# A change to a kernel

A Trainium2 kernel in raw Bass. Each change is traced through the code before it is run; then its result is given, and at the end why.

## The inputs

From the reference program:

~~~python
kernel_name = 'mk_perceiver_d2_seqx_r8_6a43cc'
~~~

The reference program's inputs, by name, type and shape:

~~~text
x: float32 [32, 64, 128]
ctx_1024: float32 [32, 1601, 128]
mask_Bx1xSxS2_if1: int32 [32, 1, 64, 1601]
L0_xattn_Wq: float32 [128, 128]
L0_xattn_Wk: float32 [128, 128]
L0_xattn_Wv: float32 [128, 128]
L0_xattn_gru_wih: float32 [384, 128]
L0_xattn_gru_whh: float32 [384, 128]
L0_xattn_gru_bih: float32 [384]
L0_xattn_gru_bhh: float32 [384]
L0_xattn_slot_norm_w: float32 [128]
L0_xattn_input_norm_w: float32 [128]
L0_attn_q_proj: float32 [128, 32]
L0_attn_k_proj: float32 [128, 32]
L0_ffn_gate_weight: float32 [8, 128]
L0_ffn_ln_gamma: float32 [128]
L0_ffn_ln_beta: float32 [128]
L0_ffn_wi: float32 [8, 128, 512]
L0_ffn_wo: float32 [8, 512, 128]
L0_ffn_conf_w1: float32 [64, 128]
L0_ffn_conf_b1: float32 [64]
L0_ffn_conf_w2: float32 [1, 64]
L0_ffn_conf_b2: float32 [1]
L0_ffn_comp_w: float32 [1, 128]
L0_ffn_comp_b: float32 [1]
L1_xattn_Wq: float32 [128, 128]
L1_xattn_Wk: float32 [128, 128]
L1_xattn_Wv: float32 [128, 128]
L1_xattn_Wo: float32 [128, 128]
L1_xattn_bo: float32 [128]
L1_attn_Wq: float32 [128, 128]
L1_attn_Wk: float32 [128, 128]
L1_attn_Wv: float32 [128, 256]
L1_attn_Wg: float32 [128, 256]
L1_attn_Wo: float32 [256, 128]
L1_attn_g_norm_w: float32 [32]
L1_ffn_gate_w: float32 [128, 8]
L1_ffn_ew1: float32 [8, 128, 256]
L1_ffn_ew2: float32 [8, 128, 256]
L1_ffn_ew3: float32 [8, 256, 128]
L1_ffn_sw1: float32 [128, 256]
L1_ffn_sw2: float32 [128, 256]
L1_ffn_sw3: float32 [256, 128]
~~~

## The kernel

This version passes the check below. Parts that the changes do not touch are left out, as marked.

~~~python
import concourse.bass as bass
from concourse import mybir
from contextlib import ExitStack
fp32 = mybir.dt.float32
bf16 = mybir.dt.bfloat16
i32 = mybir.dt.int32
ALU = mybir.AluOpType
ACT = mybir.ActivationFunctionType
AX = mybir.AxisListType
B, S, D, M = 32, 64, 128, 1601
T = B * S // 128
NC_ = -(-M // 128)
FULL = M // 128
TAIL = M - 128 * FULL
GROUPS = [(c, min(4, FULL - c)) for c in range(0, FULL, 4)]
class Chain:
    def __init__(self, eng, sem, per_turn=0, turn=None):
        self.eng, self.sem, self.n, self.per_turn, self.turn = eng, sem, 0, per_turn, turn
    def __call__(self, instruction):
        self.n += 1
        instruction.then_inc(self.sem, 1)
        at = self.n if self.turn is None else self.turn * self.per_turn + self.n
        self.eng.wait_ge(self.sem, at)
    def close(self):
        assert self.turn is None or self.n == self.per_turn, (self.n, self.per_turn)
def bc(ap, n):
    return ap.unsqueeze(2).to_broadcast([ap.shape[0], ap.shape[1], n])
class Memory:
    def __init__(self, nc, ctx, tag):
        self.nc, self.ctx, self.tag, self.sems = nc, ctx, tag, []
        ctx.callback(self.clear)
    def sb(self, name, shape, dt=fp32):
        return self.ctx.enter_context(self.nc.sbuf_tensor(f"{self.tag}_{name}", shape, dt))
    def ps(self, name, shape=(128, 512), dt=fp32):
        return self.ctx.enter_context(self.nc.psum_tensor(f"{self.tag}_{name}", list(shape), dt))
    def sem(self, name):
        self.sems.append(self.nc.alloc_semaphore(f"{self.tag}_{name}"))
        return self.sems[-1]
# ... lines 39 to 43 left out
        self.centred, self.squared, self.variance = m.sem("ln_centred"), m.sem("ln_squared"), m.sem("ln_variance")
        self.rstd, self.normed, self.transposed = m.sem("ln_rstd"), m.sem("ln_normed"), m.sem("ln_transposed")
# ... lines 46 to 49 left out
        link(nc.vector.tensor_reduce(out=st[:, 0, h], in_=X[:, h, :], op=ALU.add, axis=AX.X))
# ... lines 51 to 54 left out
        link(nc.vector.tensor_reduce(out=st[:, 2, h], in_=work[:, h, :], op=ALU.add, axis=AX.X))
# ... lines 56 to 73 left out
def transpose_out_dve(nc, dve, XNT, banks, s):
    for q in range(0, T // 4, 2):
        dve.wait_ge(s.transposed, q + 1)
        nc.vector.tensor_copy(XNT[:, 512 * q:512 * q + 512], banks[q][:, :]).then_inc(s.xnt_dve, 1)
def transpose_out_act(nc, act, XNT, banks, s):
    for q in range(1, T // 4, 2):
        act.wait_ge(s.transposed, q + 1)
        nc.scalar.activation(XNT[:, 512 * q:512 * q + 512], banks[q][:, :], ACT.Copy).then_inc(s.xnt_act, 1)
def norm_block(nc, c, tag, eps=1e-5, x_out=False):
    with ExitStack() as ctx:
# ... lines 84 to 86 left out
        s, own = NormSems(m), m.sem("dve_own")
# ... lines 88 to 104 left out
def setup_stage(nc, c, p):
    with ExitStack() as ctx:
# ... lines 107 to 111 left out
        mq_ps, wc_ps = m.ps("mq"), m.ps("wc")
        loaded, x_loaded, zeroed, wk_scaled, folded = (m.sem(n) for n in ("loaded", "x_loaded", "zeroed", "wk_scaled", "folded"))
        own = m.sem("dve_own")
        loads = [(wq, p["L0_xattn_Wq"]), (wk, p["L0_xattn_Wk"]), (wv, p["L0_xattn_Wv"]), (wih, p["wihT"]),
                 (c.whhT, p["whhT"]), (bih, p["bih3"]), (bhh, p["bhh3"]), (ws, p["ws_col"]), (wp, p["wp_col"])]
        with nc.Block() as block:
            @block.sync
            def _(sp):
                sp.dma_start(c.X[:, :, :], p["x"].rearrange("b s d -> (b s) d").rearrange("(t p) d -> p t d", p=128)).then_inc(x_loaded, 16)
# ... lines 121 to 126 left out
            def _(pool):
                nc.gpsimd.memset(c.ones[:, :], 1.0)
                nc.gpsimd.memset(c.half[:, :], -0.5)
                nc.gpsimd.memset(c.ident[:, :], 0.0).then_inc(zeroed, 1)
                pool.wait_ge(zeroed, 1)
                nc.gpsimd.affine_select(out=c.ident[:, :], in_=c.ident[:, :], compare_op=ALU.not_equal, fill=1.0,
                                        base=0, pattern=[[-1, 128]], channel_multiplier=1).then_inc(zeroed, 1)
                pool.wait_ge(zeroed, 2)
            @block.vector
            def _(dve):
                link = Chain(dve, own)
                dve.wait_ge(loaded, 16 * (len(loads) + 1))
                nc.vector.tensor_tensor(wkw[:, :], wk[:, :], wpb[:, :], ALU.mult).then_inc(wk_scaled, 1)
                link(nc.vector.tensor_tensor(c.bias[:, 0:3], bih[:, :], bhh[:, :], ALU.add))
                link(nc.vector.tensor_scalar(c.bias[:, 0:2], c.bias[:, 0:2], 0.5, None, ALU.mult))
                nc.vector.tensor_copy(c.bias[:, 3:4], bih[:, 2:3])
                nc.vector.tensor_copy(c.bias[:, 4:5], bhh[:, 2:3])
                dve.wait_ge(folded, 2)
                nc.vector.tensor_scalar(c.mq[:, :], mq_ps[:, 0:128], ws[:, 0:1], float(D) ** -0.5, ALU.mult, ALU.mult)
                link(nc.vector.tensor_scalar(c.wcT[:, :], wc_ps[:, 0:384], wp[:, 0:1], None, ALU.mult))
            @block.tensor
            def _(pe):
# ... lines 149 to 497 stand in the diff
        m = Memory(nc, ctx, "la")
        wq, wk = m.sb("wq", [128, E]), m.sb("wk", [128, E])
        qe, ke, kv = m.sb("q_expT", [E, T * 128]), m.sb("k_exp", [128, T, E]), m.sb("kv", [E, B, D + 1])
        z = m.sb("z", [128, 2, T])
        bank = [m.ps(f"bank{q}") for q in range(8)]
        loaded, q_mm, q_exp, k_mm, k_exp, kv_mm, kv_out, num_mm, ones_set, done = (m.sem(n) for n in (
            "loaded", "q_projected", "q_exp", "k_projected", "k_exp", "kv_summed", "kv_copied", "numerators", "ones_set", "added"))
        own = m.sem("dve_own")
        PER = 3
        SETS = [(t, min(PER, T - t)) for t in range(0, T, PER)]
        with nc.Block() as block:
            @block.sync
# ... lines 510 to 513 left out
            def _(pe):
# ... lines 515 to 518 left out
                for q in range(4):
                    nc.tensor.matmul(bank[q][0:E, :], wq[:, :], c.XNT[:, 512 * q:512 * q + 512], start=True, stop=True).then_inc(q_mm, 1)
# ... lines 521 to 544 left out
            def _(dve):
# ... lines 546 to 551 left out
                for n, (t0, k) in enumerate(SETS):
                    dve.wait_ge(num_mm, n + 1)
                    sums = bank[n][:, 0:k * (D + 1)].rearrange("p (t d) -> p t d", d=D + 1)[:, :, D]
# ... lines 555 to 561 left out
def capacity_moe_stage(nc, c, p):
    X8, I, CAP = 8, 512, 256
    J, SL = I // 128, CAP // 128
    TRASH = X8 * CAP
    with ExitStack() as ctx:
# ... lines 567 to 572 left out
        before, rev, offs = m.sb("before", [128, 128]), m.sb("rev", [128, X8]), m.sb("offs", [128, X8])
        lg, w1, w2, oh = (m.sb(n, [128, T, X8]) for n in ("logits", "work1", "work2", "onehot"))
        col = m.sb("col", [128, 8, T])
# ... lines 576 to 579 left out
        slots_dram = nc.dram_tensor("slots_in", (TRASH + 128 * T, D), fp32, kind="Internal").ap()
        eout_dram = nc.dram_tensor("slots_out", (TRASH + 128, D), fp32, kind="Internal").ap()
        s, own = NormSems(m), m.sem("dve_own")
        loaded, w_loaded, const, zero, zeroed, logit, expd, chose, ranked, routed = (m.sem(n) for n in (
            "loaded", "w_loaded", "const", "zero", "zeroed", "logits", "exp", "chosen", "ranks", "routed"))
        sent, back, turned, dt_out, up, act_out, down, eo, eo_out, got, added, trashed, dve_up = (m.sem(n) for n in (
            "sent", "back", "turned", "dispT", "up", "hidden", "down", "expert_rows", "stored", "gathered", "added", "trashed", "dve_up"))
        with nc.Block() as block:
            @block.sync
            def _(sp):
# ... lines 590 to 598 left out
                for e in range(X8):
                    sp.wait_ge(eo, e + 1)
                    rows = eout_dram[CAP * e:CAP * e + CAP, :].rearrange("(t p) d -> p t d", p=128)
# ... lines 602 to 729 left out
def masked_attention_stage(nc, c, p):
# ... lines 731 to 743 left out
    with ExitStack() as ctx:
# ... lines 745 to 753 left out
        V = [m.sb(f"v{k}", [128, NC_, NP, F + 1]) for k in range(2)]
# ... lines 755 to 766 left out
        OB, PB, MB = m.ps("sums"), m.ps("proj"), m.ps("misc")
# ... lines 768 to 775 left out
        ctx_loaded = [m.sem(f"ctx_loaded{k}") for k in range(2)]
        stacked = [m.sem(f"k_stacked{a}") for a in range(2)]
        own, own_first, own_last = m.sem("dve_own"), m.sem("dve_own_first"), m.sem("dve_own_last")
# ... lines 779 to 904 left out
                def prepare(b, k):
                    if not (isinstance(b, int) and b < 2):
                        pool.wait_ge(scored2, 2 * NC_ * (b - 1))
                    pool.wait_ge(mask_loaded, 32 * b + 32)
                    pool.sem_inc(pool_passed, 1)
                    nc.gpsimd.tensor_scalar(mb[k][:, :], mraw[:, :], 0, MASKED, ALU.is_equal, ALU.mult).then_inc(mask_ready, 1)
                    q = QR[:, :, bass.ds(64 * b, S)].unsqueeze(2).to_broadcast([ROWS, NP, 2, S])
                    blocks = blkq[0:ROWS, :].unsqueeze(1).unsqueeze(3).to_broadcast([ROWS, NP, 2, S])
                    nc.gpsimd.tensor_tensor(Q[k][0:ROWS, :, :].rearrange("p n (h q) -> p n h q", h=2), q, blocks, ALU.mult).then_inc(q_ready, 1)
# ... lines 914 to 944 left out
                def score(b, k, a, r):
                    j, (o, w) = r // 4, PIECES[r % 4]
                    n = 16 * (2 * b + a) + r
                    if r == 0:
                        if a == 0:
                            pe.wait_ge(q_ready, b + 1)
                        pe.wait_ge(stacked[a], STACKED * (b + 1))
                    if not (isinstance(n, int) and n < 2):
                        pe.wait_ge(maxed, n - 1)
                    nc.tensor.matmul(S1[r % 2][:, 0:w], Q[k][0:ROWS, 4 * a + j, :], KS[k][0:ROWS, 4 * a + j, o:o + w], start=True, stop=True).then_inc(scored, 1)
# ... lines 955 to 972 left out
                def weigh(v, s, kb, av, ch):
                    h = 128 if ch < FULL else TAIL
                    if ch == 0:
                        if not (isinstance(v, int) and v == 0):
                            pe.wait_ge(o_read, v)
                    pe.wait_ge(exped, NC_ * v + ch + 1)
                    for j in range(4):
                        last = nc.tensor.matmul(OB[32 * j:32 * j + F + 1, 128 * av:128 * av + 128], V[kb][0:h, ch, 4 * av + j, :],
                                                ET[(NC_ * s + ch) % NE][0:h, 128 * j:128 * j + 128], start=(ch == 0), stop=(ch == NC_ - 1))
                    last.then_inc(weighed, 1)
# ... lines 983 to 1141 left out
def retention_stage(nc, c, p):
    NH, DQ, DV = 8, 16, 32
    HH, NG = 2, 4
    with ExitStack() as ctx:
# ... lines 1146 to 1151 left out
        qr, kr, QB = c.XN[:, :, :].rearrange("p t d -> p (t d)"), m.sb("k_rot", [128, T * 128]), m.sb("q_blocks", [128, HH, T * 128])
        V, G, P = m.sb("v", [128, T, 256]), m.sb("gate", [128, T, 256]), m.sb("weights", [128, T, 512])
        O, ms = V, m.sb("ms", [128, 3, T * NH])
# ... lines 1155 to 1157 left out
        (loaded, qk_mm, roped, blocked, vg_mm, v_out, g_act, g_out, s_mm, p_out, o_mm, o_sq, o_ms, o_rs, o_done, t_mm, t_act, y_mm, added, own, half_set) = (
            m.sem(n) for n in ("loaded", "qk_projected", "roped", "q_blocked", "vg_projected", "v_out", "gate_tanh", "gate_out", "scored", "decayed",
                               "o_summed", "o_squared", "o_meansq", "o_rstd", "o_done", "turned", "turned_out", "y_projected", "added", "dve_own", "half_set"))
# ... lines 1161 to 1243 left out
        with nc.Block() as block:
# ... lines 1245 to 1262 left out
            def _(pool):
                for n in range(4):
                    pool.wait_ge(o_ms, n + 1)
                    part = slice(4 * NH * n, 4 * NH * n + 4 * NH)
                    nc.gpsimd.tensor_tensor(ms[:, 2, part], ms[:, 1, part], big_half[:, part], ALU.pow).then_inc(o_rs, 1)
            @block.vector
            def _(dve):
                link = Chain(dve, own)
                link.n = 8
                sq = QB[:, :, :].rearrange("p h n -> p (h n)")
                for n in range(4):
                    part = slice(4 * NH * n, 4 * NH * n + 4 * NH)
# ... lines 1275 to 1284 left out
        with nc.Block() as block:
# ... lines 1286 to 1307 left out
            def _(dve):
                for q in range(4):
                    dve.wait_ge(y_mm, q + 1)
                    xs = c.X[:, 4 * q:4 * q + 4, :]
                    nc.vector.tensor_tensor(xs, bank[4 + q][:, :].rearrange("p (t d) -> p t d", d=D), xs, ALU.add).then_inc(added, 1)
def top2_moe_stage(nc, c, p):
    X8, H = 8, 256
    J, Q = H // 128, 4
    N = X8 + 1
    with ExitStack() as ctx:
        m = Memory(nc, ctx, "tm")
        w1, w2, w3 = m.sb("w1", [128, N, H]), m.sb("w2", [128, N, H]), m.sb("w3", [128, N, J, D])
        gw = m.sb("gate", [128, X8])
        lg, a1, a2, o1, o2 = (m.sb(n, [128, T, X8]) for n in ("logits", "work1", "work2", "first", "second"))
        col, wt = m.sb("col", [128, 8, T]), m.sb("weights", [128, T, N])
        rev = m.sb("rev", [128, X8])
        SIL = [m.sb(f"silu{k}", [128, 512]) for k in range(3)]
        G = [m.sb(f"hidden{k}", [128, J, 512]) for k in range(3)]
        bank = [m.ps(f"bank{q}") for q in range(8)]
        g_loaded, w_loaded, rev_set, logit, expd, shifted, weighed, up, silu, gated, down, added, own = (m.sem(n) for n in (
            "g_loaded", "w_loaded", "rev_set", "logits", "exp", "shifted", "weighed", "up", "silu", "gated", "down", "added", "dve_own"))
        with nc.Block() as block:
# ... lines 1330 to 1377 left out
            def _(act):
                act.wait_ge(shifted, 1)
                nc.scalar.activation(col[:, 3, :], col[:, 2, :], ACT.Exp).then_inc(expd, 1)
# ... lines 1381 to 1386 left out
            def _(dve):
# ... lines 1388 to 1402 left out
                nc.vector.tensor_tensor(col[:, 2, :], col[:, 1, :], col[:, 0, :], ALU.subtract).then_inc(shifted, 1)
# ... lines 1404 to 1412 left out
                def gate(e, q):
                    for j in range(J):
                        n = (e * Q + q) * J + j
                        dve.wait_ge(silu, n + 1)
                        nc.vector.tensor_tensor(G[(n // J) % 3][:, j, :], bank[2 * (n % 3) + 1][:, :], SIL[n % 3][:, :], ALU.mult).then_inc(gated, 1)
                def collect(e, q):
# ... lines 1419 to 1423 left out
                    last.then_inc(added, 1)
                    if n >= 1:
                        dve.wait_ge(added, n)
# ... lines 1427 to 1435 left out
def store_stage(nc, c, out):
    with ExitStack() as ctx:
        m = Memory(nc, ctx, "st")
        stored = m.sem("stored")
        with nc.Block() as block:
            @block.sync
            def _(sp):
                sp.dma_start(out.rearrange("b s d -> (b s) d").rearrange("(t p) d -> p t d", p=128), c.X[:, :, :]).then_inc(stored, 16)
                sp.wait_ge(stored, 16)
def perceiver(nc, p, out):
    with ExitStack() as ctx:
        m = Memory(nc, ctx, "c")
        c = Common()
        c.X, c.XN, c.XNT = m.sb("X", [128, T, D]), m.sb("XN", [128, T, D]), m.sb("XNT", [128, T * 128])
        c.ident, c.ones, c.half = m.sb("ident", [128, 128]), m.sb("ones", [128, 128]), m.sb("minus_half", [128, 16])
# ... lines 1451 to 1457 stand in the diff
        capacity_moe_stage(nc, c, p)
        norm_block(nc, c, "n3")
        masked_attention_stage(nc, c, p)
        norm_block(nc, c, "n4")
        retention_stage(nc, c, p)
        norm_block(nc, c, "n5")
        top2_moe_stage(nc, c, p)
        store_stage(nc, c, out)
def rotary_tables(np):
    NH, DQ = 8, 16
    inv = 1.0 / 10000.0 ** (np.arange(0, DQ, 2, dtype=np.float32) / DQ)
    ang = (np.arange(S, dtype=np.float32)[None, :] * inv.astype(np.float32)[:, None]).astype(np.float32)
# ... lines 1470 to 1473 left out
    diff = np.arange(S)[None, :] - np.arange(S)[:, None]
# ... lines 1475 to 1516 left out
~~~

## The check

Each version is built for the chip and then run in the instruction-level simulator with its race detector on. The run must end, and the outputs must be finite and agree with the reference within bounds. A version can fail by a data race, a semaphore race, a deadlock, NaN or inf, wrong values, a read of memory that it has not written, or a refusal by the build. The simulator fills memory that was never written with NaN and refuses most reads of bytes that still belong to an earlier tile. The race detector takes semaphore waits and drains, with what follows from them, as order. Queue order serves between TensorE's matmuls and transposes, except in the row-tile case below; on another engine it does not order a compute instruction's write after an earlier compute instruction's read, whatever the distance. It also counts as data races, when nothing orders them, two engines on one PSUM bank and 32-partition quadrant, reads included; two matmuls from different row tiles of one tiling mode into one bank and quadrant; and two Pool instructions in which different Q7 cores both read or both write the same 16 partitions, the cores being counted from each operand's start partition. A wait on an engine's compute instruction covers its earlier compute instructions. Most reads of SBUF or PSUM bytes last written under another tensor's name are refused, padding included.

## Change 1, to the kernel above

~~~diff
--- before.py
+++ after.py
@@ -149,349 +149,321 @@
                 pe.wait_ge(wk_scaled, 1)
                 nc.tensor.matmul(mq_ps[:, 0:128], wq[:, :], wkw[:, :], start=True, stop=True).then_inc(folded, 1)
                 nc.tensor.matmul(wc_ps[:, 0:384], wv[:, :], wih[:, :], start=True, stop=True).then_inc(folded, 1)
-def slot_attention_stage(nc, c, ctx_dram):
+def slot_attention_stage(nc, c, ctx_dram, ctxT_dram):
     R, L, NB = 3, 4, 2
-    STEPS = R * L
-    TURNS = B // (L * NB)
+    TURN = R * L
+    STEPS = B // NB * R
     EPS = 1e-6
-    SUM, GRU = 1, 2
     with ExitStack() as ctx:
         m = Memory(nc, ctx, "sa")
         pn = [[m.sb(f"pn{l}{b}", [128, NC_, D + 1]) for b in range(NB)] for l in range(L)]
-        pnT = [[m.sb(f"pnT{l}{b}", [128, NC_ * 128]) for b in range(NB)] for l in range(L)]
+        pT = [[m.sb(f"ctxT{l}{b}", [128, NC_ * 128]) for b in range(NB)] for l in range(L)]
         e = [[m.sb(f"e{l}{b}", [128, NC_, S]) for b in range(NB)] for l in range(L)]
         ms = [[m.sb(f"ms{l}{b}", [128, 3, NC_]) for b in range(NB)] for l in range(L)]
         col = [[m.sb(f"col{l}{b}", [128, 3, NC_]) for b in range(NB)] for l in range(L)]
-        slT, slsq = ([m.sb(f"{n}{l}", [128, 128]) for l in range(L)] for n in ("slotsT", "slots_sq"))
+        sq = [m.sb(f"ctx_sq{b}", [128, NC_, D]) for b in range(NB)]
+        slT = [[m.sb(f"slotsT{l}{k}", [128, 128]) for k in range(2)] for l in range(L)]
+        slsq = [m.sb(f"slots_sq{l}", [128, 128]) for l in range(L)]
         sc = [m.sb(f"sc{l}", [128, 4]) for l in range(L)]
-        qn, un, uT, nn = (m.sb(n, [128, 128]) for n in ("qn", "un", "uT", "nn"))
+        qn, un, uT = (m.sb(n, [128, 128]) for n in ("qn", "un", "uT"))
         qT = [m.sb(f"qT{k}", [128, 128]) for k in range(2)]
-        tr, hn = m.sb("tr", [128, 2, 128]), m.sb("hn", [128, 2, 128])
+        hn = m.sb("hn", [128, 2, 128])
         Sb = [m.ps(f"scores{b}", [128, 1024]) for b in range(NB)]
         QB, G = m.ps("query"), m.ps("gates")
         U = [m.ps(f"u{k}") for k in range(2)]
-        squared, meansq, rstd, normed, turned, turned_act, turned_dve, slots_in, out_turned, added = (m.sem(n) for n in (
-            "ctx_squared", "ctx_meansq", "ctx_rstd", "ctx_normed", "ctxT_psum", "ctxT_act", "ctxT_dve",
-            "slots_in", "out_turned", "x_added"))
-        (sl_sq, q_nat, sl_meansq, sl_rstd, q_scaled, q_turned, q_ready, scored, centred, exped, slot_sum, attn,
+        squared, meansq, rstd, normed, slots_in, out_turned, added = (m.sem(n) for n in (
+            "ctx_squared", "ctx_meansq", "ctx_rstd", "ctx_norms", "slots_in", "out_turned", "x_added"))
+        (sl_sq, q_nat, sl_meansq, sl_rstd, q_scaled, q_turned, q_ready, scored, centred, scaled, exped, slot_sum, weight, attn,
          summed, u_inv, u_scaled, u_turned, u_ready, gates, rz, n_in, n_out, slots) = (m.sem(n) for n in (
             "slots_squared", "q_natural", "slots_meansq", "slots_rstd", "q_scaled", "q_turned", "q_ready", "scored", "centred",
-            "exped", "slot_sum_inv", "attn_ready", "u_summed", "u_inv", "u_scaled", "u_turned", "u_ready", "gates", "rz",
-            "n_in", "n_out", "slots_new"))
-        lane_loaded = [m.sem(f"ctx_loaded{l}") for l in range(L)]
-        zeroed, own_first, own, own_last = m.sem("zeroed"), m.sem("dve_own_first"), m.sem("dve_own"), m.sem("dve_own_last")
-        def none(x):
-            return isinstance(x, int) and x <= 0
+            "scaled", "exped", "slot_sum_inv", "weight", "attn_ready", "u_summed", "u_inv", "u_scaled", "u_turned", "u_ready",
+            "gates", "rz", "n_in", "n_out", "slots_new"))
+        rows_loaded = [[m.sem(f"ctx_loaded{l}{b}") for b in range(NB)] for l in range(L)]
+        turned_loaded = [m.sem(f"ctxT_loaded{l}") for l in range(L)]
+        zeroed, own = m.sem("zeroed"), m.sem("dve_own")
+        def pair_of(s):
+            return L * (s // TURN) + s % L
+        def round_of(s):
+            return s % TURN // L
+        def slots_of(s):
+            return slT[s % L][s // TURN % 2]
+        def prepared_at(s):
+            for b in range(NB):
+                first = s + 2 - b
+                if first < STEPS and round_of(first) == 0:
+                    yield pair_of(first), first % L, b
         with nc.Block() as block:
             @block.sync
             def _(sp):
-                def load(i, l):
+                def load_turned(p, l):
                     for b in range(NB):
-                        rows = ctx_dram[bass.ds(NB * L * i + NB * l + b, 1), :, :].rearrange("a m d -> (a m) d")
-                        sp.dma_start(pn[l][b][:, 0:FULL, 0:D], rows[0:128 * FULL, :].rearrange("(p c) d -> p c d", p=128)).then_inc(lane_loaded[l], 16)
-                        sp.dma_start(pn[l][b][0:TAIL, FULL, 0:D], rows[128 * FULL:M, :]).then_inc(lane_loaded[l], 16)
+                        sp.dma_start(pT[l][b][:, 0:M], ctxT_dram[NB * p + b, :, :]).then_inc(turned_loaded[l], 16)
+                def load_rows(p, l):
+                    for b in range(NB):
+                        rows = ctx_dram[NB * p + b, :, :]
+                        sp.dma_start(pn[l][b][:, 0:FULL, 0:D], rows[0:128 * FULL, :].rearrange("(c p) d -> p c d", p=128)).then_inc(rows_loaded[l][b], 16)
+                        sp.dma_start(pn[l][b][0:TAIL, FULL, 0:D], rows[128 * FULL:M, :]).then_inc(rows_loaded[l][b], 16)
                 sp.wait_ge(zeroed, 1)
                 for l in range(L):
-                    load(0, l)
-                with sp.Fori(0, TURNS - 1) as i:
-                    for l in range(L):
-                        sp.wait_ge(summed, STEPS * i + STEPS - L + l + 1)
-                        load(i + 1, l)
+                    load_rows(l, l)
+                    load_turned(l, l)
+                for s in range(STEPS - L):
+                    if round_of(s) == R - 1:
+                        sp.wait_ge(scored, NB * s + NB)
+                        load_turned(pair_of(s + L), s % L)
+                        sp.wait_ge(summed, s + 1)
+                        load_rows(pair_of(s + L), s % L)
             @block.gpsimd
             def _(pool):
-                def prepare(p, l):
-                    for b in range(NB):
-                        pool.wait_ge(meansq, NB * p + b + 1)
-                        nc.gpsimd.tensor_tensor(ms[l][b][:, 2, :], ms[l][b][:, 1, :], c.half[:, 0:NC_], ALU.pow).then_inc(rstd, 1)
-                        pool.wait_ge(rstd, NB * p + b + 1)
-                        nc.gpsimd.tensor_tensor(pn[l][b][:, :, 0:D], pn[l][b][:, :, 0:D], bc(ms[l][b][:, 2, :], D), ALU.mult).then_inc(normed, 1)
-                def query(s, l):
+                def norms(p, l, b):
+                    pool.wait_ge(meansq, NB * p + b + 1)
+                    nc.gpsimd.tensor_tensor(ms[l][b][:, 2, :], ms[l][b][:, 1, :], c.half[:, 0:NC_], ALU.pow).then_inc(rstd, 1)
+                    pool.wait_ge(rstd, NB * p + b + 1)
+                    nc.gpsimd.tensor_tensor(pn[l][b][:, :, D:D + 1], ms[l][b][:, 1, :].unsqueeze(2), ms[l][b][:, 2, :].unsqueeze(2), ALU.mult).then_inc(normed, 1)
+                def query(s):
+                    l = s % L
                     pool.wait_ge(sl_meansq, s + 1)
                     nc.gpsimd.tensor_tensor(sc[l][:, 1:2], sc[l][:, 0:1], c.half[:, 0:1], ALU.pow).then_inc(sl_rstd, 1)
-                def step(i, n, last):
-                    s, l = STEPS * i + n, n % L
-                    if not (last and n == STEPS - 1):
-                        query(s + 1, (n + 1) % L)
+                def scale(s, b):
+                    l = s % L
+                    pool.wait_ge(rstd, NB * pair_of(s) + b + 1)
+                    pool.wait_ge(centred, NB * s + b + 1)
+                    nc.gpsimd.tensor_tensor(e[l][b][:, :, :], e[l][b][:, :, :], bc(ms[l][b][:, 2, :], S), ALU.mult).then_inc(scaled, 1)
+                def weigh(s, b):
+                    l = s % L
+                    pool.wait_ge(slot_sum, NB * s + b + 1)
+                    nc.gpsimd.tensor_tensor(col[l][b][:, 2, :], col[l][b][:, 1, :], ms[l][b][:, 2, :], ALU.mult).then_inc(weight, 1)
+                    pool.wait_ge(weight, NB * s + b + 1)
+                    nc.gpsimd.tensor_tensor(e[l][b][:, :, :], e[l][b][:, :, :], bc(col[l][b][:, 2, :], S), ALU.mult).then_inc(attn, 1)
+                query(0)
+                for s in (-2, -1):
+                    for p, l, b in prepared_at(s):
+                        norms(p, l, b)
+                for s in range(STEPS):
+                    if s + 1 < STEPS:
+                        query(s + 1)
                     for b in range(NB):
-                        pool.wait_ge(slot_sum, NB * s + b + 1)
-                        nc.gpsimd.tensor_tensor(e[l][b][:, :, :], e[l][b][:, :, :], bc(col[l][b][:, 2, :], S), ALU.mult).then_inc(attn, 1)
-                    if n < 2:
-                        prepare(L * i + n + 2, n + 2)
-                    elif n >= STEPS - 2 and not last:
-                        prepare(L * (i + 1) + n - (STEPS - 2), n - (STEPS - 2))
-                query(0, 0)
-                prepare(0, 0)
-                prepare(1, 1)
-                for n in range(STEPS):
-                    step(0, n, False)
-                with pool.Fori(1, TURNS - 1) as i:
-                    for n in range(STEPS):
-                        step(i, n, False)
-                for n in range(STEPS):
-                    step(TURNS - 1, n, True)
+                        scale(s, b)
+                    for b in range(NB):
+                        weigh(s, b)
+                    for p, l, b in prepared_at(s):
+                        norms(p, l, b)
             @block.scalar
             def _(act):
-                def prepare(p, i, l):
-                    act.wait_ge(lane_loaded[l], 32 * NB * (i + 1))
-                    for b in range(NB):
-                        nc.scalar.activation(pnT[l][b][:, :].rearrange("p (c d) -> p c d", d=D), pn[l][b][:, :, 0:D], ACT.Square).then_inc(squared, 1)
-                def turn_rows(p, l):
-                    for b in range(NB):
-                        for q in (0, 2):
-                            act.wait_ge(turned, 4 * (NB * p + b) + q + 1)
-                            nc.scalar.activation(pnT[l][b][:, 512 * q:512 * q + 512], Sb[q // 2][:, 0:512], ACT.Copy).then_inc(turned_act, 1)
-                def square(l):
-                    nc.scalar.activation(slsq[l][:, :], slT[l][:, :], ACT.Square).then_inc(sl_sq, 1)
-                def scale_q(s, l):
+                def prepare(p, l, b):
+                    act.wait_ge(rows_loaded[l][b], 32 * (p // L + 1))
+                    if NB * p + b >= NB:
+                        act.wait_ge(meansq, NB * p + b - NB + 1)
+                    nc.scalar.activation(sq[b][:, :, :], pn[l][b][:, :, 0:D], ACT.Square).then_inc(squared, 1)
+                def square(s):
+                    nc.scalar.activation(slsq[s % L][:, :], slots_of(s)[:, :], ACT.Square).then_inc(sl_sq, 1)
+                def scale_q(s):
                     act.wait_ge(sl_rstd, s + 1)
-                    nc.scalar.activation(qn[:, :], QB[:, 0:128], ACT.Copy, scale=sc[l][:, 1:2]).then_inc(q_scaled, 1)
-                def copy_q(s, n):
+                    nc.scalar.activation(qn[:, :], QB[:, 0:128], ACT.Copy, scale=sc[s % L][:, 1:2]).then_inc(q_scaled, 1)
+                def copy_q(s):
                     act.wait_ge(q_turned, s + 1)
-                    nc.scalar.activation(qT[n % 2][:, :], QB[:, 0:128], ACT.Copy).then_inc(q_ready, 1)
-                def exp(s, l, b):
-                    act.wait_ge(centred, NB * s + b + 1)
+                    nc.scalar.activation(qT[s % 2][:, :], QB[:, 0:128], ACT.Copy).then_inc(q_ready, 1)
+                def exp(s, b):
+                    l = s % L
+                    act.wait_ge(scaled, NB * s + b + 1)
                     nc.scalar.activation(e[l][b][:, :, :], e[l][b][:, :, :], ACT.Exp).then_inc(exped, 1)
-                def step(i, n, last, scores=True):
-                    s, l, g = STEPS * i + n, n % L, (n - GRU) % L
-                    k = s - GRU + 1
-                    gru = not none(k)
-                    ahead = scores and not (last and n == STEPS - 1)
-                    if n < L and scores:
-                        turn_rows(L * i + l, l)
-                    if ahead and (n + 1) % STEPS < L:
-                        act.wait_ge(slots_in, L * i + (n + 2 if n < L else L + 1))
-                        square((n + 1) % L)
-                    if gru:
-                        act.wait_ge(u_inv, k)
-                        nc.scalar.activation(un[:, :], U[g % 2][:, 0:D], ACT.Copy, scale=sc[g][:, 3:4]).then_inc(u_scaled, 1)
-                        act.wait_ge(u_turned, k)
-                        nc.scalar.activation(uT[:, :], U[g % 2][:, 0:128], ACT.Copy).then_inc(u_ready, 1)
-                    if scores:
-                        exp(s, l, 0)
-                    if ahead:
-                        scale_q(s + 1, (n + 1) % L)
-                    if gru:
-                        act.wait_ge(gates, k)
-                        if not none(k - 1):
-                            act.wait_ge(slots, k - 1)
-                        nc.scalar.activation(tr[:, 0, :], G[:, 0:128], ACT.Tanh, bias=c.bias[:, 0:1], scale=0.5)
-                        nc.scalar.activation(tr[:, 1, :], G[:, 128:256], ACT.Tanh, bias=c.bias[:, 1:2], scale=0.5).then_inc(rz, 1)
-                    if scores:
-                        exp(s, l, 1)
-                    if ahead:
-                        copy_q(s + 1, n + 1)
-                    if gru:
-                        act.wait_ge(n_in, k)
-                        nc.scalar.activation(nn[:, :], hn[:, 1, :], ACT.Tanh, bias=c.bias[:, 3:4]).then_inc(n_out, 1)
-                    if gru and (n - GRU) % STEPS < STEPS - L:
-                        act.wait_ge(slots, k)
-                        square(g)
-                    if scores and n < 2:
-                        prepare(L * i + n + 2, i, n + 2)
-                    elif scores and n >= STEPS - 2 and not last:
-                        prepare(L * (i + 1) + n - (STEPS - 2), i + 1, n - (STEPS - 2))
-                prepare(0, 0, 0)
+                def update(t):
+                    act.wait_ge(u_inv, t + 1)
+                    nc.scalar.activation(un[:, :], U[t % 2][:, 0:D], ACT.Copy, scale=sc[t % L][:, 3:4]).then_inc(u_scaled, 1)
+                    act.wait_ge(u_turned, t + 1)
+                    nc.scalar.activation(uT[:, :], U[t % 2][:, 0:128], ACT.Copy).then_inc(u_ready, 1)
+                def gate(t):
+                    act.wait_ge(gates, t + 1)
+                    nc.scalar.activation(U[t % 2][:, 128:256], G[:, 0:128], ACT.Tanh, bias=c.bias[:, 0:1], scale=0.5)
+                    nc.scalar.activation(U[t % 2][:, 256:384], G[:, 128:256], ACT.Tanh, bias=c.bias[:, 1:2], scale=0.5).then_inc(rz, 1)
+                def candidate(t):
+                    act.wait_ge(n_in, t + 1)
+                    nc.scalar.activation(U[t % 2][:, 384:512], hn[:, 1, :], ACT.Tanh, bias=c.bias[:, 3:4]).then_inc(n_out, 1)
                 act.wait_ge(slots_in, 1)
                 square(0)
-                scale_q(0, 0)
-                copy_q(0, 0)
-                prepare(1, 0, 1)
-                for n in range(STEPS):
-                    step(0, n, False)
-                with act.Fori(1, TURNS - 1) as i:
-                    for n in range(STEPS):
-                        step(i, n, False)
-                for n in range(STEPS):
-                    step(TURNS - 1, n, True)
-                for n in range(GRU):
-                    step(TURNS, n, True, scores=False)
+                scale_q(0)
+                copy_q(0)
+                for s in (-2, -1):
+                    for p, l, b in prepared_at(s):
+                        prepare(p, l, b)
+                for s in range(STEPS + 2):
+                    t, gru = s - 2, 0 <= s - 2
+                    ahead = s + 1 < STEPS
+                    if ahead and round_of(s + 1) == 0:
+                        act.wait_ge(slots_in, pair_of(s + 1) + 1)
+                        square(s + 1)
+                    if gru:
+                        update(t)
+                    if s < STEPS:
+                        exp(s, 0)
+                    if ahead:
+                        scale_q(s + 1)
+                    if gru:
+                        gate(t)
+                    if ahead:
+                        copy_q(s + 1)
+                    if gru:
+                        candidate(t)
+                    if s < STEPS:
+                        exp(s, 1)
+                    if gru and round_of(t) < R - 1:
+                        act.wait_ge(slots, t + 1)
+                        square(t + L)
+                    for p, l, b in prepared_at(s):
+                        prepare(p, l, b)
             @block.vector
             def _(dve):
-                def prepare(p, l, link):
-                    for b in range(NB):
-                        dve.wait_ge(squared, NB * p + b + 1)
-                        link(nc.vector.tensor_reduce(out=ms[l][b][:, 0, :], in_=pnT[l][b][:, :].rearrange("p (c d) -> p c d", d=D), op=ALU.add, axis=AX.X))
-                        nc.vector.tensor_scalar(ms[l][b][:, 1, :], ms[l][b][:, 0, :], 1.0 / D, EPS, ALU.mult, ALU.add).then_inc(meansq, 1)
-                def turn_rows(p, l):
-                    for b in range(NB):
-                        for q in (1, 3):
-                            w = min(512, NC_ * 128 - 512 * q)
-                            dve.wait_ge(turned, 4 * (NB * p + b) + q + 1)
-                            nc.vector.tensor_copy(pnT[l][b][:, 512 * q:512 * q + w], Sb[q // 2][:, 512:512 + w]).then_inc(turned_dve, 1)
-                def start(i, l):
-                    nc.vector.tensor_copy(slT[l][:, :], c.XNT[:, bass.ds(128 * (L * i + l), 128)]).then_inc(slots_in, 1)
-                def centre(s, l, b, link):
+                def prepare(p, l, b, link):
+                    dve.wait_ge(squared, NB * p + b + 1)
+                    link(nc.vector.tensor_reduce(out=ms[l][b][:, 0, :], in_=sq[b][:, :, :], op=ALU.add, axis=AX.X))
+                    nc.vector.tensor_scalar(ms[l][b][:, 1, :], ms[l][b][:, 0, :], 1.0 / D, EPS, ALU.mult, ALU.add).then_inc(meansq, 1)
+                def begin(s):
+                    p = pair_of(s)
+                    nc.vector.tensor_copy(slots_of(s)[:, :], c.XNT[:, 128 * p:128 * p + 128]).then_inc(slots_in, 1)
+                def centre(s, b, link):
+                    l = s % L
                     view = Sb[b][:, 0:NC_ * S].rearrange("p (c s) -> p c s", s=S)
                     dve.wait_ge(scored, NB * s + b + 1)
                     link(nc.vector.tensor_reduce(out=col[l][b][:, 0, :], in_=view, op=ALU.max, axis=AX.X))
                     nc.vector.tensor_tensor(e[l][b][:, :, :], view, bc(col[l][b][:, 0, :], S), ALU.subtract).then_inc(centred, 1)
-                def total(s, l, b, link):
+                def total(s, b, link):
+                    l = s % L
                     dve.wait_ge(exped, NB * s + b + 1)
-                    link(nc.vector.tensor_reduce(out=col[l][b][:, 1, :], in_=e[l][b][:, :, :], op=ALU.add, axis=AX.X))
-                    nc.vector.reciprocal(col[l][b][:, 2, :], col[l][b][:, 1, :]).then_inc(slot_sum, 1)
-                def finish(i, n):
-                    tile = L * i + (n - 1 - GRU) % L - (0 if n == STEPS - 1 else L)
-                    dve.wait_ge(out_turned, tile + 1)
-                    xs = c.X[:, bass.ds(tile, 1), :]
-                    nc.vector.tensor_tensor(xs, QB[:, 256:384].unsqueeze(1), xs, ALU.add).then_inc(added, 1)
-                def query(s, l):
+                    link(nc.vector.tensor_reduce(out=col[l][b][:, 0, :], in_=e[l][b][:, :, :], op=ALU.add, axis=AX.X))
+                    nc.vector.reciprocal(col[l][b][:, 1, :], col[l][b][:, 0, :]).then_inc(slot_sum, 1)
+                def finish(t):
+                    p = pair_of(t)
+                    dve.wait_ge(out_turned, p + 1)
+                    nc.vector.tensor_tensor(c.X[:, p, :], U[t % 2][:, 256:384], c.X[:, p, :], ALU.add).then_inc(added, 1)
+                def query(s):
                     dve.wait_ge(q_nat, s + 1)
-                    nc.vector.tensor_scalar(sc[l][:, 0:1], QB[:, 128:129], 1.0 / D, EPS, ALU.mult, ALU.add).then_inc(sl_meansq, 1)
-                def step(i, n, last, link, scores=True):
-                    s, l, g = STEPS * i + n, n % L, (n - GRU) % L
-                    k = s - GRU + 1
-                    gru = not none(k)
-                    ahead = scores and not (last and n == STEPS - 1)
-                    if n < L and scores:
-                        turn_rows(L * i + l, l)
-                    if (n - 1 - GRU) % STEPS >= STEPS - L and (n == STEPS - 1 or not none(s - STEPS + 1)):
-                        finish(i, n)
-                    if ahead and (n + 1) % STEPS < L:
-                        start(i if n < L else i + 1, (n + 1) % L)
-                    if gru:
-                        dve.wait_ge(summed, k)
-                        link(nc.vector.tensor_scalar(sc[g][:, 2:3], U[g % 2][:, D:D + 1], EPS, None, ALU.add))
-                        nc.vector.reciprocal(sc[g][:, 3:4], sc[g][:, 2:3]).then_inc(u_inv, 1)
-                    if scores:
-                        centre(s, l, 0, link)
-                    if ahead:
-                        query(s + 1, (n + 1) % L)
-                    if scores:
-                        centre(s, l, 1, link)
-                    if gru:
-                        dve.wait_ge(rz, k)
-                        link(nc.vector.tensor_scalar(hn[:, 0, :], G[:, 384:512], c.bias[:, 4:5], 0.5, ALU.add, ALU.mult))
-                        link(nc.vector.scalar_tensor_tensor(out=hn[:, 0, :], in0=tr[:, 0, :], scalar=1.0, in1=hn[:, 0, :], op0=ALU.add, op1=ALU.mult))
-                        nc.vector.tensor_tensor(hn[:, 1, :], G[:, 256:384], hn[:, 0, :], ALU.add).then_inc(n_in, 1)
-                    if scores:
-                        total(s, l, 0, link)
-                    if gru:
-                        dve.wait_ge(n_out, k)
-                        link(nc.vector.tensor_tensor(slT[g][:, :], slT[g][:, :], nn[:, :], ALU.subtract))
-                        link(nc.vector.scalar_tensor_tensor(out=hn[:, 0, :], in0=tr[:, 1, :], scalar=1.0, in1=slT[g][:, :], op0=ALU.add, op1=ALU.mult))
-                        nc.vector.scalar_tensor_tensor(out=slT[g][:, :], in0=hn[:, 0, :], scalar=0.5, in1=nn[:, :],
-                                                       op0=ALU.mult, op1=ALU.add).then_inc(slots, 1)
-                    if scores:
-                        total(s, l, 1, link)
-                    if scores and n < 2:
-                        prepare(L * i + n + 2, n + 2, link)
-                    elif scores and n >= STEPS - 2 and not last:
-                        prepare(L * (i + 1) + n - (STEPS - 2), n - (STEPS - 2), link)
+                    nc.vector.tensor_scalar(sc[s % L][:, 0:1], QB[:, 128:129], 1.0 / D, EPS, ALU.mult, ALU.add).then_inc(sl_meansq, 1)
+                def invert(t, link):
+                    g = t % L
+                    dve.wait_ge(summed, t + 1)
+                    link(nc.vector.tensor_scalar(sc[g][:, 2:3], U[t % 2][:, D:D + 1], EPS, None, ALU.add))
+                    nc.vector.reciprocal(sc[g][:, 3:4], sc[g][:, 2:3]).then_inc(u_inv, 1)
+                def reset(t, link):
+                    dve.wait_ge(rz, t + 1)
+                    link(nc.vector.tensor_scalar(hn[:, 0, :], G[:, 384:512], c.bias[:, 4:5], 0.5, ALU.add, ALU.mult))
+                    link(nc.vector.scalar_tensor_tensor(out=hn[:, 0, :], in0=U[t % 2][:, 128:256], scalar=1.0, in1=hn[:, 0, :], op0=ALU.add, op1=ALU.mult))
+                    nc.vector.tensor_tensor(hn[:, 1, :], G[:, 256:384], hn[:, 0, :], ALU.add).then_inc(n_in, 1)
+                def renew(t, link):
+                    new = slots_of(t)
+                    dve.wait_ge(n_out, t + 1)
+                    link(nc.vector.tensor_tensor(new[:, :], new[:, :], U[t % 2][:, 384:512], ALU.subtract))
+                    link(nc.vector.scalar_tensor_tensor(out=hn[:, 0, :], in0=U[t % 2][:, 256:384], scalar=1.0, in1=new[:, :], op0=ALU.add, op1=ALU.mult))
+                    nc.vector.scalar_tensor_tensor(out=new[:, :], in0=hn[:, 0, :], scalar=0.5, in1=U[t % 2][:, 384:512],
+                                                   op0=ALU.mult, op1=ALU.add).then_inc(slots, 1)
                 for l in range(L):
                     for b in range(NB):
-                        nc.vector.memset(pn[l][b][:, FULL, 0:D], 0.0)
-                        last = nc.vector.memset(pn[l][b][:, :, D:D + 1], 1.0)
+                        nc.vector.memset(pT[l][b][:, M:NC_ * 128], 0.0)
+                        last = nc.vector.memset(pn[l][b][:, FULL, 0:D], 0.0)
                 last.then_inc(zeroed, 1)
-                link = Chain(dve, own_first)
-                start(0, 0)
-                query(0, 0)
-                prepare(0, 0, link)
-                prepare(1, 1, link)
-                for n in range(STEPS):
-                    step(0, n, False, link)
-                OWN = L * NB + STEPS * (1 + 2 * NB + 2 + 2)
-                with dve.Fori(1, TURNS - 1) as i:
-                    link = Chain(dve, own, OWN, i - 1)
-                    for n in range(STEPS):
-                        step(i, n, False, link)
-                    link.close()
-                link = Chain(dve, own_last)
-                for n in range(STEPS):
-                    step(TURNS - 1, n, True, link)
-                for n in range(GRU):
-                    step(TURNS, n, True, link, scores=False)
-                finish(TURNS, GRU)
+                link = Chain(dve, own)
+                begin(0)
+                query(0)
+                for s in (-2, -1):
+                    for p, l, b in prepared_at(s):
+                        prepare(p, l, b, link)
+                for s in range(STEPS + 3):
+                    t, gru = s - 2, 0 <= s - 2 < STEPS
+                    ahead = s + 1 < STEPS
+                    if ahead and round_of(s + 1) == 0:
+                        begin(s + 1)
+                    if gru:
+                        invert(t, link)
+                    if s < STEPS:
+                        centre(s, 0, link)
+                    if s >= 3 and round_of(s - 3) == R - 1:
+                        finish(s - 3)
+                    if ahead:
+                        query(s + 1)
+                    if s < STEPS:
+                        centre(s, 1, link)
+                    if gru:
+                        reset(t, link)
+                    if s < STEPS:
+                        total(s, 0, link)
+                    if gru:
+                        renew(t, link)
+                    if s < STEPS:
+                        total(s, 1, link)
+                    for p, l, b in prepared_at(s):
+                        prepare(p, l, b, link)
             @block.tensor
             def _(pe):
-                def turn_rows(p, l, s):
-                    if not none(s):
-                        pe.wait_ge(centred, NB * s)
-                    for b in range(NB):
-                        if b and not none(s):
-                            sums(s, (l - SUM) % L)
-                        pe.wait_ge(normed, NB * p + b + 1)
-                        for q in range(4):
-                            if b:
-                                pe.wait_ge((turned_act, turned_dve)[q % 2], 2 * (NB * p + b - 1) + q // 2 + 1)
-                            for ch in range(4 * q, min(4 * q + 4, NC_)):
-                                o = 128 * (ch % 8)
-                                last = nc.tensor.transpose(Sb[q // 2][:, o:o + 128], pn[l][b][:, ch, 0:D], c.ident[:, :])
-                            last.then_inc(turned, 1)
-                def score(s, l, b, n):
-                    if not none(NB * s + b - 1):
-                        pe.wait_ge(centred, NB * s + b - 1)
+                def score(s, b):
+                    l = s % L
+                    if b == 0:
+                        pe.wait_ge(q_ready, s + 1)
+                        if round_of(s) == 0:
+                            pe.wait_ge(turned_loaded[l], 16 * NB * (s // TURN + 1))
+                    if s > 0:
+                        pe.wait_ge(centred, NB * (s - 1) + b + 1)
                     for ch in range(NC_):
-                        last = nc.tensor.matmul(Sb[b][:, S * ch:S * ch + S], pnT[l][b][:, 128 * ch:128 * ch + 128],
-                                                qT[n % 2][:, S * b:S * b + S], start=True, stop=True)
+                        last = nc.tensor.matmul(Sb[b][:, S * ch:S * ch + S], pT[l][b][:, 128 * ch:128 * ch + 128],
+                                                qT[s % 2][:, S * b:S * b + S], start=True, stop=True)
                     last.then_inc(scored, 1)
-                def sums(s, p):
-                    pe.wait_ge(attn, NB * s)
+                def sums(s):
+                    l = s % L
+                    pe.wait_ge(attn, NB * s + NB)
+                    if round_of(s) == 0:
+                        pe.wait_ge(normed, NB * (pair_of(s) + 1))
+                    if s >= 2:
+                        pe.wait_ge(slots, s - 1)
+                        if round_of(s - 2) == R - 1:
+                            pe.wait_ge(added, pair_of(s - 2) + 1)
                     for ch in range(NC_):
                         h = 128 if ch < FULL else TAIL
                         for b in range(NB):
-                            last = nc.tensor.matmul(U[p % 2][S * b:S * b + S, 0:D + 1], e[p][b][0:h, ch, :],
-                                                    pn[p][b][0:h, ch, :], start=(ch == 0), stop=(ch == NC_ - 1))
+                            last = nc.tensor.matmul(U[s % 2][S * b:S * b + S, 0:D + 1], e[l][b][0:h, ch, :],
+                                                    pn[l][b][0:h, ch, :], start=(ch == 0), stop=(ch == NC_ - 1))
                     last.then_inc(summed, 1)
-                def gate(k, g):
-                    pe.wait_ge(u_ready, k)
-                    if not none(k - 1):
-                        pe.wait_ge(n_in, k - 1)
+                def turn_update(t):
+                    pe.wait_ge(u_scaled, t + 1)
+                    nc.tensor.transpose(U[t % 2][:, 0:128], un[:, :], c.ident[:, :]).then_inc(u_turned, 1)
+                def gate(t):
+                    pe.wait_ge(u_ready, t + 1)
+                    if t > 0:
+                        pe.wait_ge(n_in, t)
                     for out, f, parts in ((0, 0, "xh"), (1, 1, "xh"), (2, 2, "x"), (3, 2, "h")):
                         for part in parts:
-                            w, v = (c.wcT, uT) if part == "x" else (c.whhT, slT[g])
+                            w, v = (c.wcT, uT) if part == "x" else (c.whhT, slots_of(t))
                             last = nc.tensor.matmul(G[:, 128 * out:128 * out + 128], w[:, 128 * f:128 * f + 128], v[:, :], start=(part == parts[0]), stop=(part == parts[-1]))
                     last.then_inc(gates, 1)
-                def query(i, n):
-                    s, l = STEPS * i + n, n % L
+                def turn_out(t):
+                    pe.wait_ge(slots, t + 1)
+                    nc.tensor.transpose(U[t % 2][:, 256:384], slots_of(t)[:, :], c.ident[:, :]).then_inc(out_turned, 1)
+                def query(s):
+                    l = s % L
                     pe.wait_ge(sl_sq, s + 1)
                     nc.tensor.matmul(QB[:, 128:129], slsq[l][:, :], c.ones[:, 0:1], start=True, stop=True)
-                    nc.tensor.matmul(QB[:, 0:128], slT[l][:, :], c.mq[:, :], start=True, stop=True).then_inc(q_nat, 1)
-                def flip_q(s):
+                    nc.tensor.matmul(QB[:, 0:128], slots_of(s)[:, :], c.mq[:, :], start=True, stop=True).then_inc(q_nat, 1)
+                def flip_query(s):
                     pe.wait_ge(q_scaled, s + 1)
                     nc.tensor.transpose(QB[:, 0:128], qn[:, :], c.ident[:, :]).then_inc(q_turned, 1)
-                def step(i, n, scores=True, sum_before=True, ahead=True):
-                    s, l, g = STEPS * i + n, n % L, (n - GRU) % L
-                    k = s - GRU + 1
-                    gru = not none(k)
-                    if n < L and scores:
-                        turn_rows(L * i + l, l, s)
-                    if scores:
-                        pe.wait_ge(q_ready, s + 1)
-                        if n < L:
-                            pe.wait_ge(turned_act, 2 * NB * (L * i + l + 1))
-                            pe.wait_ge(turned_dve, 2 * NB * (L * i + l + 1))
-                        score(s, l, 0, n)
+                query(0)
+                flip_query(0)
+                for s in range(STEPS + 3):
+                    t, gru = s - 2, 0 <= s - 2 < STEPS
+                    ahead = s + 1 < STEPS
+                    if s < STEPS:
+                        score(s, 0)
                     if gru:
-                        pe.wait_ge(u_scaled, k)
-                        nc.tensor.transpose(U[g % 2][:, 0:128], un[:, :], c.ident[:, :]).then_inc(u_turned, 1)
-                    if (n - 1 - GRU) % STEPS >= STEPS - L and (n == STEPS - 1 or not none(s - STEPS + 1)):
-                        pe.wait_ge(added, L * i + (n - 1 - GRU) % L + (1 if n == STEPS - 1 else 1 - L))
+                        turn_update(t)
+                    if s >= 3 and round_of(s - 3) == R - 1:
+                        turn_out(s - 3)
                     if ahead:
-                        query(i, n + 1)
-                    if scores:
-                        score(s, l, 1, n)
+                        query(s + 1)
+                    if s < STEPS:
+                        score(s, 1)
                     if gru:
-                        gate(k, g)
+                        gate(t)
                     if ahead:
-                        flip_q(s + 1)
-                    if sum_before and (n >= L or not scores):
-                        sums(s, (n - SUM) % L)
-                    if gru and (n - GRU) % STEPS >= STEPS - L:
-                        pe.wait_ge(slots, k)
-                        if ahead:
-                            pe.wait_ge(q_ready, s + 2)
-                        nc.tensor.transpose(QB[:, 256:384], slT[g][:, :], c.ident[:, :]).then_inc(out_turned, 1)
-                query(0, 0)
-                flip_q(0)
-                for n in range(STEPS):
-                    step(0, n)
-                with pe.Fori(1, TURNS - 1) as i:
-                    for n in range(STEPS):
-                        step(i, n)
-                for n in range(STEPS):
-                    step(TURNS - 1, n, ahead=n < STEPS - 1)
-                step(TURNS, 0, scores=False, ahead=False)
-                step(TURNS, 1, scores=False, sum_before=False, ahead=False)
+                        flip_query(s + 1)
+                    if 1 <= s <= STEPS:
+                        sums(s - 1)
 def linear_attention_stage(nc, c, p):
     E = 32
     with ExitStack() as ctx:
@@ -1451,7 +1423,7 @@
         c.mq, c.wcT, c.whhT, c.bias = m.sb("mq", [128, 128]), m.sb("wcT", [128, 384]), m.sb("whhT", [128, 384]), m.sb("bias", [128, 5])
         setup_stage(nc, c, p)
         norm_block(nc, c, "n0")
-        slot_attention_stage(nc, c, p["ctx"])
+        slot_attention_stage(nc, c, p["ctx"], p["ctxT"])
         norm_block(nc, c, "n1")
         linear_attention_stage(nc, c, p)
         norm_block(nc, c, "n2")
~~~

### Trace

1. Hunks in order.
- Signature: gains `ctxT_dram`, and the call passes `p["ctxT"]`.
- Buffers: `pnT` becomes loaded `pT`; `sq` (2) is new; `slT` doubles; `tr` and `nn` leave SBUF for columns 128:512 of `U[t % 2]`.
- Semaphores: `turned*` are dropped; `scaled`, `weight`, `rows_loaded[l][b]` and `turned_loaded[l]` are new.
- Helpers: `pair_of`, `round_of`, `slots_of` and `prepared_at` are new.
- sync: unrolled loads, with the row layout now `(c p)`.
- gpsimd: `norms` writes column D of `pn`; `scale` and `weigh` are new.
- scalar, vector, tensor: `Fori` loops are unrolled, and preparation is staggered by `b`.

2. Space. Per partition the stage holds `pn` 53664, `pT` 53248, `e` 26624, `sq` 13312, `ms` and `col` 2496, `slT` 4096, `slsq` 2048, `sc` 64, `qn`/`un`/`uT` 1536, `qT` 1024 and `hn` 1024, so 159136 bytes. The common tensors add about 29268, giving 188404 against roughly 208 KiB = 212992 usable. PSUM is 2+2+1+1+1+1 = 8 banks. Both fit.

3. Names and counts. The first tuple has 7 targets and 7 strings. The second has 24 targets and 24 strings. Who supplies `ctxT` is decided in lines left out; the verdict does not use it.

4. Arithmetic. `pT` column `128*ch + p` must match row `p` of chunk `ch`; `rearrange("(c p) d -> p c d", p=128)` makes it match. Raw scores minus their maximum, times a positive rstd, equal the old centred scores. Column D is `ms1 * ms1**-0.5`, and `weigh` multiplies by rstd, so the denominator is again the plain attention sum. Padding columns `M:NC_ * 128` are zeroed, and the column D of the padded rows is finite and unused by the `h = TAIL` matmul. This closes.

5. Operand legality. Does a VectorE instruction in `reset` or `renew` take two PSUM tensors? The pairs are `U` with `hn`, `G` with `hn`, `new` with `U`, `hn` with `U`. Each has one PSUM input, which is what the Trainium skill's PSUM page allows. ScalarE writes fp32 into `U`, a 4-byte dtype. Legal.

6. Load counts. `rows_loaded[l][b]` gets two DMAs of 16 per turn, and ScalarE waits for `32 * (p // L + 1)`: 32 for p=0, 64 for p=4, 128 for p=12. `turned_loaded[l]` gets 32 per turn against `16 * NB * (s // TURN + 1)`. The reload for s=8 targets `pair_of(12)` = 4 and waits for `scored` 18 and `summed` 9. These agree.

7. Staggering by hand. `prepared_at(s)` uses `first = s + 2 - b`, with b=0 first.
- s=-2: b=0 gives first=0, yielding (0,0,0). b=1 gives first=-1, `round_of(-1)` = 11//4 = 2, nothing.
- s=-1: b=0 gives first=1, round 0, yielding (1,1,0). b=1 gives first=0, yielding (0,0,1).
- s=0: (2,2,0), then (1,1,1).
- s=1: (3,3,0), then (2,2,1).
- s=2: (3,3,1).
So the order of (p,b) is (0,0), (1,0), (0,1), (2,0), (1,1), (3,0), (2,1), (3,1). The position in this order differs from `NB * p + b + 1`, which gives 1, 3, 2, 5, 4, 7, 6, 8. Each waiter that uses the formula has to be tested.

8. `squared`, ScalarE to VectorE. For (1,0) VectorE waits for 3 while ScalarE's own square of it is the second. ScalarE's third, (0,1), needs only its rows, since `NB * p + b` = 1 is below NB. ScalarE's second needs `meansq` 1, given by VectorE's first. So 3 is reached. VectorE's (0,1) then waits for 2, already covered by the earlier 3. (2,0) waits for 5, which ScalarE gives with (1,1). Over-waiting here is harmless and under-waiting is covered by program order.

9. Reuse of `sq`. At (3,1) ScalarE waits for `meansq` 6, but the last reader of `sq[1]`, (2,1), is seventh. Is that a race? ScalarE's `exp(2, 0)` earlier waits for `scaled`, which follows `centred` of step 2, issued by VectorE after (2,1). A wait on an engine's compute instruction covers its earlier compute instructions, so it would be ordered.

10. `meansq` into Pool. `norms(1, 1, 0)` waits for `meansq` 3. VectorE delivers its third with (0,1), whose wait is `squared` 2, and nothing it needs comes from Pool's norms. Pool passes.

11. `rstd`, Pool on itself. The lines are `...ALU.pow).then_inc(rstd, 1)` followed by `pool.wait_ge(rstd, NB * p + b + 1)`. The only increment of `rstd` is this one, once per call of `norms`.
- Call 1, (0,0): count 1, wait 1, passes.
- Call 2, (p=1, b=0): count 2, wait 2*1+0+1 = 3.
The third increment belongs to call 3, (0,1), which stands behind this wait in Pool's own stream. Could another engine supply it? `sl_rstd` is a different semaphore, and no line on sync, scalar, vector or tensor increments `rstd`. Pool therefore stops here on every schedule, before its loop over s. In the old code the order was b=0, b=1 of one p, so count and formula agreed.

12. What the rest does. Pool never issues `scale(0, 0)`, so `scaled` stays 0. ScalarE first runs its prologue and `square(1)`, then stops at `act.wait_ge(scaled, 1)` in `exp(0, 0)`. VectorE centres both halves and stops at `dve.wait_ge(exped, 1)`; before that it passes `query(1)`, whose `q_nat` 2 comes from `sl_sq` 2. TensorE stops at `q_scaled` 2 in `flip_query(1)`. SP stops at `scored` 18. Nothing is left that can advance Pool.

13. Does a fault come before the stop? VectorE's `query(0)` and ScalarE's `scale_q(0)` both read bank `QB`, but `sl_meansq` → Pool → `sl_rstd` orders them. `query(1)` writes `QB` after TensorE waited for `q_ready` 1 in `score(0, 0)`, after `copy_q(0)`. `scores0` and `scores1` are read only after `scored` 1 and 2. `sq[0]` is rewritten for (1,0) after `meansq` 1. The memsets of `pn` and `pT` precede the DMAs through `zeroed`. No race, unwritten read or NaN shows in this stretch.

14. Weighing. The self-wait on `rstd` is certain and independent of timing, and it is met in the prologue. The under-waits in steps 8 and 9 are closed by other order. The forecast is a hang, with Pool waiting for `rstd` to reach 3 while it stands at 2.

Verdict before the run: it deadlocks (chance of passing: 2 in 100).

### Result

The version deadlocked.

~~~text
DeadlockException: Deadlock detected!
simulate(): machine quiescent with 27 timeline(s) still parked — deadlock:
  core 0 I-1257: parked on SemWait { wait: SyncWait { sync_type: semaphore, id: 116, ant_name: Some("sa_scaled"), wait_mode: sem_ge_imm, wait_value: Some(1), wait_reg: None }, receive_overhead_ns: 8 }
  core 0 I-2292: parked on SemWait { wait: SyncWait { sync_type: semaphore, id: 117, ant_name: Some("sa_exped"), wait_mode: sem_ge_imm, wait_value: Some(1), wait_reg: None }, receive_overhead_ns: 7 }
[cut]
~~~

## Trying a fix

Step 11 already found this fault: Pool's `rstd` wait for 3 in `norms(1, 1, 0)`, with the count at 2, holds back `scale(0, 0)`. The printed waits on `sa_scaled` and `sa_exped` for 1 match step 12; the message is cut before Pool's own line.

~~~diff
--- before.py
+++ after.py
@@ -172,6 +172,7 @@
         QB, G = m.ps("query"), m.ps("gates")
         U = [m.ps(f"u{k}") for k in range(2)]
-        squared, meansq, rstd, normed, slots_in, out_turned, added = (m.sem(n) for n in (
-            "ctx_squared", "ctx_meansq", "ctx_rstd", "ctx_norms", "slots_in", "out_turned", "x_added"))
+        squared, meansq, rstd, normed = ([m.sem(f"{n}{b}") for b in range(NB)] for n in (
+            "ctx_squared", "ctx_meansq", "ctx_rstd", "ctx_norms"))
+        slots_in, out_turned, added = (m.sem(n) for n in ("slots_in", "out_turned", "x_added"))
         (sl_sq, q_nat, sl_meansq, sl_rstd, q_scaled, q_turned, q_ready, scored, centred, scaled, exped, slot_sum, weight, attn,
          summed, u_inv, u_scaled, u_turned, u_ready, gates, rz, n_in, n_out, slots) = (m.sem(n) for n in (
@@ -217,8 +218,8 @@
             def _(pool):
                 def norms(p, l, b):
-                    pool.wait_ge(meansq, NB * p + b + 1)
-                    nc.gpsimd.tensor_tensor(ms[l][b][:, 2, :], ms[l][b][:, 1, :], c.half[:, 0:NC_], ALU.pow).then_inc(rstd, 1)
-                    pool.wait_ge(rstd, NB * p + b + 1)
-                    nc.gpsimd.tensor_tensor(pn[l][b][:, :, D:D + 1], ms[l][b][:, 1, :].unsqueeze(2), ms[l][b][:, 2, :].unsqueeze(2), ALU.mult).then_inc(normed, 1)
+                    pool.wait_ge(meansq[b], p + 1)
+                    nc.gpsimd.tensor_tensor(ms[l][b][:, 2, :], ms[l][b][:, 1, :], c.half[:, 0:NC_], ALU.pow).then_inc(rstd[b], 1)
+                    pool.wait_ge(rstd[b], p + 1)
+                    nc.gpsimd.tensor_tensor(pn[l][b][:, :, D:D + 1], ms[l][b][:, 1, :].unsqueeze(2), ms[l][b][:, 2, :].unsqueeze(2), ALU.mult).then_inc(normed[b], 1)
                 def query(s):
                     l = s % L
@@ -227,5 +228,5 @@
                 def scale(s, b):
                     l = s % L
-                    pool.wait_ge(rstd, NB * pair_of(s) + b + 1)
+                    pool.wait_ge(rstd[b], pair_of(s) + 1)
                     pool.wait_ge(centred, NB * s + b + 1)
                     nc.gpsimd.tensor_tensor(e[l][b][:, :, :], e[l][b][:, :, :], bc(ms[l][b][:, 2, :], S), ALU.mult).then_inc(scaled, 1)
@@ -253,7 +254,7 @@
                 def prepare(p, l, b):
                     act.wait_ge(rows_loaded[l][b], 32 * (p // L + 1))
-                    if NB * p + b >= NB:
-                        act.wait_ge(meansq, NB * p + b - NB + 1)
-                    nc.scalar.activation(sq[b][:, :, :], pn[l][b][:, :, 0:D], ACT.Square).then_inc(squared, 1)
+                    if p > 0:
+                        act.wait_ge(meansq[b], p)
+                    nc.scalar.activation(sq[b][:, :, :], pn[l][b][:, :, 0:D], ACT.Square).then_inc(squared[b], 1)
                 def square(s):
                     nc.scalar.activation(slsq[s % L][:, :], slots_of(s)[:, :], ACT.Square).then_inc(sl_sq, 1)
@@ -315,7 +316,7 @@
             def _(dve):
                 def prepare(p, l, b, link):
-                    dve.wait_ge(squared, NB * p + b + 1)
+                    dve.wait_ge(squared[b], p + 1)
                     link(nc.vector.tensor_reduce(out=ms[l][b][:, 0, :], in_=sq[b][:, :, :], op=ALU.add, axis=AX.X))
-                    nc.vector.tensor_scalar(ms[l][b][:, 1, :], ms[l][b][:, 0, :], 1.0 / D, EPS, ALU.mult, ALU.add).then_inc(meansq, 1)
+                    nc.vector.tensor_scalar(ms[l][b][:, 1, :], ms[l][b][:, 0, :], 1.0 / D, EPS, ALU.mult, ALU.add).then_inc(meansq[b], 1)
                 def begin(s):
                     p = pair_of(s)
@@ -410,5 +411,6 @@
                     pe.wait_ge(attn, NB * s + NB)
                     if round_of(s) == 0:
-                        pe.wait_ge(normed, NB * (pair_of(s) + 1))
+                        for b in range(NB):
+                            pe.wait_ge(normed[b], pair_of(s) + 1)
                     if s >= 2:
                         pe.wait_ge(slots, s - 1)
~~~

For each `b`, `prepared_at` yields pairs in ascending order, so a semaphore per `b` makes `p + 1` the true count for `squared`, `meansq`, `rstd` and `normed`; the staggering stays. Reuse of `sq[b]` and the column D read in `sums` are now waited for exactly. Four semaphores are added, which should fit. The remaining risk is a fault past the prologue, in the reuse of `U` or the arithmetic, which the stop had hidden; its printed waits appear to order it. Chance of passing: 85 in 100.

The patched version passed the check.

The pass confirms that the version runs to the end with correct outputs and no race found; it was not run on a chip. The patch cures the fault: each `b` now counts its own pairs. It keeps the staggering and costs four semaphores. Once the four names are lists, every user has to index them; the run does not show that the old waits in `scale`, `sums` and the reuse of `sq[b]` were faults.

## Why change 1 failed

The deciding rule is that a wait must be reachable by increments not queued behind it. Before the change each pair was prepared `b` = 0, then `b` = 1, so the issue order equalled `NB * p + b + 1`. A chip would be expected to hang too (not run), since the Trainium skill's page on debugging hangs lists unsatisfiable semaphore waits as a cause.

The trace in hindsight. The forecast was right. Step 11 decided it. The order in step 7, the 188404 bytes and 8 banks in step 2, and the counts in steps 3 and 6 hold when recounted. Step 7 promised a test of each waiter, but `rstd` in `scale` and `normed` in `sums` were left out. In `scale(0, 1)` the wait asks for 2 while (0,1) is third; with only `norms` repaired, its own wait on `rstd`, earlier on Pool, would cover it. In `sums`, `NB * (pair_of(s) + 1)` asks for 2 while (0,1) is third; the `attn` wait before it covers Pool's earlier `norms`. The patched version makes both waits exact, and its pass bears out the steps on space and arithmetic, and shows that the lines left out supply `ctxT`, which step 3 left open.

To carry over. When a change alters the order in which a shared counter's producers are issued, list that order by hand and compare each wait value with the producer's position, first where an engine waits on its own increments.
